# A change to a kernel

A Trainium2 kernel in raw Bass. Each change is traced through the code before it is run; then its result is given, and at the end why.

## The inputs

From the reference program:

~~~python
kernel_name = 'mk_recurrent_d2_jaxref_r8_7cdef3'
~~~

The reference program's inputs, by name, type and shape:

~~~text
L0_attn_batch: float32 [4, 1024, 128]
L0_attn_Wq: float32 [128, 128]
L0_attn_bq: float32 [128]
L0_attn_Wk: float32 [128, 128]
L0_attn_bk: float32 [128]
L0_attn_Wv: float32 [128, 128]
L0_attn_bv: float32 [128]
L0_attn_Wo: float32 [128, 128]
L0_attn_bo: float32 [128]
L0_ffn_ln1_w: float32 [128]
L0_ffn_ln1_b: float32 [128]
L0_ffn_ln2_w: float32 [128]
L0_ffn_ln2_b: float32 [128]
L0_ffn_conv_w: float32 [128, 1, 3]
L0_ffn_attn_w: float32 [128, 384]
L0_ffn_proj_w: float32 [128, 128]
L0_ffn_router_w: float32 [128, 4]
L0_ffn_expert_wv: float32 [4, 128, 1024]
L0_ffn_expert_proj: float32 [4, 512, 128]
L1_attn_w_qkv: float32 [384, 128]
L1_attn_w_proj: float32 [128, 128]
L1_ffn_Wqkv: float32 [6, 128, 3072]
L1_ffn_q_scale: float32 [6, 64]
L1_ffn_k_scale: float32 [6, 64]
L1_ffn_Wo: float32 [6, 1024, 128]
L1_ffn_ln_g: float32 [6, 128]
L1_ffn_ln_b: float32 [6, 128]
L1_ffn_W1: float32 [6, 128, 682]
L1_ffn_b1: float32 [6, 682]
L1_ffn_W2: float32 [6, 341, 128]
L1_ffn_b2: float32 [6, 128]
~~~

## The kernel

This version passes the check below. Parts that the changes do not touch are left out, as marked.

~~~python
from contextlib import ExitStack
from itertools import count
import numpy as np
import concourse.bass as bass
from concourse import mybir
ALU = mybir.AluOpType
ACT = mybir.ActivationFunctionType
# ... lines 8 to 13 stand in the diff
L = 1024
T = B * L
CH = 512
NCH = T // CH
NT = T // P
TILES = L // P
QUAD = 32
EPS = 1e-5
MASKED = -1e30
HEADS = 16
HD = C // HEADS
HG = 4
GROUPS = HEADS // HG
PRODUCTS = ((0, 0), (0, 1), (0, 2), (1, 0), (1, 1), (2, 0))
STACK = len(PRODUCTS) * HD
ROW_HALF = 64
SHIFT_ROW = 32
RING_CA = 3
STACK_LOADS = 16 * (4 * len(PRODUCTS) + 2)
E = 4
DFF = 512
LAYERS = 6
DH = 64
# ... lines 37 to 39 left out
WIN = 32
DI = int(C * 4 * 2 / 3)
DCH = [(o, min(P, DI - o)) for o in range(0, DI, P)]
QK_SCALE = 8.0
LEAST_SQUARE = 1e-24
LENGTH_SCALE = 1024.0
LOG_AND_EXP = "natural_log_exp_and_others"
FIRST_SEM = 150
class Stage:
    def __init__(self, nc, name):
        self.nc, self.name, self.ctx, self.sems = nc, name, ExitStack(), []
    def __enter__(self):
        return self
    def __exit__(self, kind, *rest):
        if kind is None and self.sems:
            self.nc.all_engine_barrier(sems_to_clear=range(FIRST_SEM, FIRST_SEM + len(self.sems)))
        self.ctx.close()
        return False
    def sem(self, name):
        number = FIRST_SEM + len(self.sems)
        self.sems.append(self.ctx.enter_context(self.nc.semaphore(f"{self.name}_{name}", num=number)))
        return self.sems[-1]
    def sb(self, name, shape, dt=F32):
        return self.ctx.enter_context(self.nc.sbuf_tensor(f"{name}_of_{self.name}", shape, dt))
class Chain:
    def __init__(self, eng, sem, n=0):
        self.eng, self.sem, self.n = eng, sem, n
    def __call__(self, ins):
        self.n += 1
        ins.then_inc(self.sem, 1)
        self.eng.wait_ge(self.sem, self.n)
def chunk(c):
    return slice(c * CH, (c + 1) * CH)
def load_constants(nc, pairs):
    with Stage(nc, "load") as st:
        loaded = st.sem("loaded")
        with nc.Block() as block:
            @block.sync
            def _(sp):
                for dst, src in pairs:
                    sp.dma_start(dst, src).then_inc(loaded, 16)
                sp.wait_ge(loaded, 16 * len(pairs))
NORM_GROUPS = (tuple(range(NCH // 2)), tuple(range(NCH // 2, NCH)))
def layernorm(nc, name, ps, k, src, dst, weight=None, bias=None, fetches=(), late_weight=False):
    with Stage(nc, name) as st:
        centred, square = st.sb("centred", [P, NT, P]), st.sb("square", [P, 2, CH])
        total, root = st.sb("total", [P, NT]), st.sb("root", [P, NT])
        turned, kept, squared, spread = (st.sem(n) for n in ("turned", "kept", "squared", "spread"))
        evened, rooted, inverted, scaled = (st.sem(n) for n in ("evened", "rooted", "inverted", "scaled"))
        late_scaled, backs, done = st.sem("late_scaled"), st.sem("backs"), st.sem("done")
# ... lines 90 to 99 left out
        with nc.Block() as block:
            @block.sync
            def _(sp):
                for to, of in fetches:
                    sp.dma_start(to, of).then_inc(fetched, 16)
                if fetches:
                    sp.wait_ge(fetched, 16 * len(fetches))
            @block.gpsimd
            def _(pool):
                for c in by_pool:
                    pool.wait_ge(inverted, 1 + (c in NORM_GROUPS[1]))
                    scale(nc.gpsimd, c).then_inc(scaled, 1)
            @block.tensor
            def _(pe):
                def turn(c):
                    if c >= 4:
                        pe.wait_ge(kept, c - 3)
                    for t in range(4):
                        a = c * CH + t * P
                        last = nc.tensor.matmul(ps[:, c % 4, t * P:(t + 1) * P], src[:, a:a + P], k["centre"][:, :],
                                                start=True, stop=True)
                    last.then_inc(turned, 1)
                def back(c):
# ... lines 123 to 129 left out
                        last = nc.tensor.transpose(ps[:, 4 + c % 4, t * P:(t + 1) * P], centred[:, 4 * c + t, :], k["ident"][:, :])
# ... lines 131 to 199 left out
    b, at = divmod(s, TILES)
    if at in TASKS_AT:
# ... lines 202 to 211 left out
        total, ratio = st.sb("total", [P, TILES]), st.sb("ratio", [P, 2, TILES])
        norm = st.sb("norm", [P, 1])
        task_ready, task_out = st.sem("task_ready"), st.sem("task_out")
        scored, topped, shifted, raised = (st.sem(n) for n in ("scored", "topped", "shifted", "raised"))
        ratios, weighed, turned, turned_out = (st.sem(n) for n in ("ratios", "weighed", "turned", "turned_out"))
        gathered, evened, chain = st.sem("gathered"), st.sem("evened"), st.sem("chain")
# ... lines 218 to 256 left out
                def turn(s):
                    pe.wait_ge(weighed, s + 1)
                    if s:
                        pe.wait_ge(turned_out, s)
                    for j in range(TILES):
                        last = nc.tensor.transpose(ps[:, 4 + j // 4, j % 4 * P:(j % 4 + 1) * P], prob[:, s % 3, j, :],
                                                   k["ident"][:, :])
                    last.then_inc(turned, 1)
                def gather(s):
                    pe.wait_ge(turned_out, s + 1)
                    if s % 4 == 0 and s:
                        pe.wait_ge(evened, s // 4)
                    for j in range(TILES):
                        last = nc.tensor.matmul(ps[:, 6, s % 4 * P:(s % 4 + 1) * P], v[:, s // TILES % 2, j, :],
                                                probT[:, s % 2, j, :], start=j == 0, stop=j == TILES - 1)
                    last.then_inc(gathered, 1)
# ... lines 273 to 305 left out
                def copy_out(s):
                    act.wait_ge(turned, s + 1)
                    if s >= 2:
                        act.wait_ge(gathered, s - 1)
                    nc.scalar.activation(probT[:, s % 2].rearrange("p j q -> p (j q)"),
                                         ps[:, 4:6, :].rearrange("p a n -> p (a n)"), ACT.Copy).then_inc(turned_out, 1)
# ... lines 312 to 370 left out
            def _(pool):
                clear_stacks(pool, nc, cleared, stacks, zeros)
                for s in range(NT):
                    pool.wait_ge(ratios, s + 1)
                    nc.gpsimd.tensor_tensor(prob[:, s % 3], prob[:, s % 3], ratio[:, s % 2].unsqueeze(2)
                                            .to_broadcast([P, TILES, P]), ALU.mult).then_inc(weighed, 1)
def causal_convolution(nc, taps, h, out):
    with Stage(nc, "conv") as st:
        chain = st.sem("chain")
# ... lines 380 to 383 left out
            def _(dve):
                link = Chain(dve, chain)
                link(nc.vector.tensor_scalar(ov, hv, taps[:, 2:3], None, ALU.mult))
                for back in (1, 2):
                    link(nc.vector.scalar_tensor_tensor(out=ov[:, :, back:], in0=hv[:, :, :L - back],
                                                        scalar=taps[:, 2 - back:3 - back], in1=ov[:, :, back:],
                                                        op0=ALU.mult, op1=ALU.add))
def causal_stacks(nc, ctx, name):
    sb = lambda n, shape: ctx.enter_context(nc.sbuf_tensor(f"{n}_of_{name}", shape, BF16))
    return [(sb(f"queries{s}", [P, HG // 2, L]), sb(f"keys{s}", [P, HG // 2, L])) for s in range(RING_CA)], sb("zeros", [2, L])
def clear_stacks(pool, nc, cleared, stacks, zeros):
    link = Chain(pool, cleared)
# ... lines 396 to 399 left out
        for half in (SHIFT_ROW, ROW_HALF + SHIFT_ROW):
# ... lines 401 to 403 left out
    for to, dram, side in zip(stacks[slot], (q_parts, k_parts), range(2)):
# ... lines 405 to 421 left out
        turned, valued = st.sem("turned"), st.sem("valued")
        high, rested, middle, low = (st.sem(n) for n in ("high", "rested", "middle", "low"))
        stored, v_out, fetched = [st.sem(f"stored{n}") for n in range(4)], st.sem("v_out"), st.sem("fetched")
# ... lines 425 to 502 left out
                def add(i):
                    pool.wait_ge(turned, i + 1)
                    pool.wait_ge(bank_used, i + 1)
                    nc.gpsimd.tensor_tensor(value[:, i % 2, :], value[:, i % 2, :], sine[:, i % 2, :], ALU.add).then_inc(valued, 1)
# ... lines 507 to 561 left out
def causal_attention(nc, name, ps, k, q_parts, k_parts, totals, inverses, vtok, stacks, zeros, proj, out, residual):
    scale = float(1.0 / np.sqrt(HD))
    with Stage(nc, name) as st:
        prob = st.sb("prob", [P, 2, HG, CH])
        values = st.sb("values", [P, 2, TILES, HG, QUAD])
        summed = st.sb("summed", [P, 2, 2, CH])
# ... lines 568 to 571 left out
        rows = st.sb("rows", [2 * HG, L], BF16)
        cleared, copied = st.sem("cleared"), st.sem("copied")
        loaded, placed = ([st.sem(f"{n}{s}") for s in range(RING_CA)] for n in ("loaded", "placed"))
# ... lines 575 to 577 left out
        scored, raised, weighed, acc_out = (st.sem(n) for n in ("scored", "raised", "weighed", "acc_out"))
# ... lines 579 to 582 left out
        def place_of(n, pieces, width):
            if pieces == 4:
                return pair[:, n % 2, n // 2 * width:(n // 2 + 1) * width]
            return pair[:, n, 0:width] if pieces == 2 else lone[:, 0:width]
        with nc.Block() as block:
# ... lines 588 to 806 left out
            def _(dve):
                pairs, lones = count(), count()
                negate, reduced = Chain(dve, negated), [0, 0]
                def maximum(m):
                    first, pieces = MAXIMA[m % NM]
                    width = strip(first // HG)[2]
                    to = top[:, first // HG:, :].rearrange("p s h -> p (s h)")[:, first % HG:first % HG + pieces]
                    if pieces == 1:
                        n = next(lones)
                        dve.wait_ge(lone_ready, n + 1)
                        nc.vector.reduce_max(to, lone[:, 0:width], AX_X).then_inc(lone_used, 1)
# ... lines 818 to 821 left out
                    if pieces == 2:
                        nc.vector.reduce_max(to, pair[:, :, 0:width], AX_X).then_inc(pair_used, 1)
                    else:
                        nc.vector.reduce_max(to.rearrange("p (j e) -> p e j", e=2),
                                             pair[:, :, 0:2 * width].rearrange("p e (j n) -> p e j n", n=width),
                                             AX_X).then_inc(pair_used, 1)
                    reduced[1] = n + 1
                def make_rows():
                    dve.wait_ge(lone_used, reduced[0])
                    dve.wait_ge(pair_used, reduced[1])
                    half = TILES // 2
# ... lines 833 to 841 left out
                def mix(b, half):
                    n = next(lones)
                    dve.wait_ge(lone_ready, n + 1)
                    at = slice(b * L + half * CH, b * L + (half + 1) * CH)
                    if residual is not None:
                        nc.vector.tensor_tensor(out[:, at], lone[:, :], residual[:, at], ALU.add).then_inc(lone_used, 1)
                    else:
                        nc.vector.tensor_copy(out[:, at], lone[:, :]).then_inc(lone_used, 1)
                    dve.wait_ge(lone_used, n + 1)
                    dve.sem_inc(done, 1)
# ... lines 852 to 872 left out
                        if i == ROWS_UNIT and G + 1 < ALL:
                            make_rows()
                        for slot in range(2):
                            between(G, i, slot)
# ... lines 877 to 896 stand in the diff
                link(nc.vector.tensor_tensor(logits[:, :, :], logits[:, :, :],
                                             best[:, :].unsqueeze(2).to_broadcast([P, NT, E]), ALU.is_equal))
                link(nc.vector.tensor_copy(mask[:, :, 0], logits[:, :, 0]))
                link(nc.vector.tensor_copy(taken[:, :], logits[:, :, 0]))
# ... lines 901 to 1005 stand in the diff
        copied, loaded, scaled = st.sem("copied"), st.sem("loaded"), st.sem("scaled")
        half = C // 2
        xv = x[:, :].rearrange("p (b t) -> p b t", b=B)
        ov = out[:, :].rearrange("p (b t) -> p b t", b=B)
        with nc.Block() as block:
            @block.scalar
            def _(act):
                nc.scalar.activation(out[0:half, :], x[0:half, :], ACT.Copy).then_inc(copied, 1)
                act.wait_ge(copied, 1)
            @block.vector
            def _(dve):
                nc.vector.tensor_copy(ov[half:, :, 1:], xv[half:, :, :L - 1]).then_inc(loaded, 1)
                nc.vector.memset(ov[half:, :, 0:1], 0.0).then_inc(loaded, 1)
                for n in range(4):
                    by = scales[:, n // 2, :].unsqueeze(1).to_broadcast([P, TILES, DH])
                    nc.vector.tensor_tensor(rope[:, n], rope[:, n], by, ALU.mult).then_inc(scaled, 1)
                dve.wait_ge(scaled, 4)
                dve.wait_ge(loaded, 2)
# ... lines 1024 to 1033 left out
def layers(nc, ps, k, w, xs, cur, fetches, w1, w2, b1, small, next_fetches):
    units = [(c, f) for c in range(NCH) for f in range(NCHUNKS)]
    LATE = FIRST_ROOTS[2][0]
    HALF = C // 2
    with Stage(nc, "layer") as st:
# ... lines 1039 to 1047 left out
        top, total = st.sb("top", [P, HEADS]), st.sb("total", [P, 2, HEADS])
# ... lines 1049 to 1053 left out
        q_turned, k_turned, scored = st.sem("q_turned"), st.sem("k_turned"), st.sem("scored")
        p_turned, weighed, projected = st.sem("p_turned"), st.sem("weighed"), st.sem("projected")
        q_squared, k_squared, logged = st.sem("q_squared"), st.sem("k_squared"), st.sem("logged")
        q_out, k_out, raised = st.sem("q_out"), st.sem("k_out"), st.sem("raised")
        p_out, o_out, v_out = st.sem("p_out"), st.sem("o_out"), st.sem("v_out")
        q_parts, k_parts, summed = st.sem("q_parts"), st.sem("k_parts"), st.sem("summed")
        guarded, inverted, topped = st.sem("guarded"), st.sem("inverted"), st.sem("topped")
        shifted, totalled, evened = st.sem("shifted"), st.sem("totalled"), st.sem("evened")
        over, added = st.sem("over"), st.sem("added")
# ... lines 1063 to 1067 left out
        tokens = lambda t: slice(t * P, (t + 1) * P)
        whole = lambda t, at: t[:].rearrange("p s h d -> p (s h d)")[:, at * CH:(at + 2) * CH].rearrange("p (s n) -> p s n", s=2)
        centred = part[:].rearrange("p s q h d -> p (s q h d)").rearrange("p (t n) -> p t n", n=P)
        squares, normed, gate, product = whole(sine, 0), whole(sine, 2), whole(square, 0), whole(square, 2)
        sums, norm_total, norm_root = st.sb("sums", [P, NT]), st.sb("norm_total", [P, NT]), st.sb("norm_root", [P, NT])
        lows, ups, turned, summed_up, centres = (st.sem(n) for n in ("lows", "ups", "turned", "summed_up", "centres"))
        squared, spread, norm_evened, norm_logged, norm_inverted = (st.sem(n) for n in ("squared", "spread", "norm_evened", "norm_logged", "norm_inverted"))
        norm_scaled, backs, outs = (st.sem(n) for n in ("norm_scaled", "backs", "outs"))
        lefts, gates, gelus, gated, net_summed, done = (st.sem(n) for n in ("lefts", "gates", "gelus", "gated", "net_summed", "done"))
# ... lines 1077 to 1079 left out
        def group_of(c):
            return [c in group for group in FIRST_ROOTS].index(True)
# ... lines 1082 to 1084 left out
        for sem, n in (
                (fetched, 16 * FETCHES), (next_in, 16 * NEXT), (q_made, NT), (k_made, NT), (v_made, NT), (q_turned, NT),
                (k_turned, NT), (scored, NT), (p_turned, NT), (weighed, NT), (projected, NT), (q_squared, NT), (k_squared, NT),
                (logged, NT), (q_out, NT), (k_out, NT), (raised, NT), (p_out, NT), (o_out, NT), (v_out, NT), (q_parts, 2 * NT),
                (k_parts, 2 * NT), (summed, 2 * NT), (guarded, NT), (inverted, NT), (topped, NT), (shifted, NT), (totalled, NT),
                (evened, NT), (over, NT), (added, NT), (q_rotated, 2 * NT), (k_rotated, 2 * NT), (q_scaled, NT), (k_scaled, NT),
# ... lines 1091 to 1108 left out
        with nc.Block() as block:
# ... lines 1110 to 1198 left out
                            nc.tensor.matmul(two_banks(SCORE_SLOT)[i * WIN:(i + 1) * WIN, h, :], k["ident_b"][rows, rows],
                                             w["band"][rows, int(t % TILES == 0 and i == 0), :], start=True, stop=False)
# ... lines 1201 to 1254 left out
                def turn(c):
                    reach(pe, l, lows, c + 1)
                    reach(pe, l, ups, c + 1)
                    reach(pe, l, centres, c)
                    for t in range(4):
                        a = c * CH + t * P
                        last = nc.tensor.transpose(ps[:, TURN_BANK, t * P:(t + 1) * P], xs[:, a:a + P], k["ident"][:, :])
                    last.then_inc(turned, 1)
                def back(c):
                    reach(pe, l, norm_scaled, c + 1)
                    reach(pe, l, outs, c)
                    for t in range(4):
                        last = nc.tensor.transpose(ps[:, BACK_BANK, t * P:(t + 1) * P], centred[:, 4 * c + t, :], k["ident"][:, :])
                    last.then_inc(backs, 1)
# ... lines 1269 to 1466 left out
                def add(t):
                    reach(dve, l, projected, t + 1)
                    nc.vector.tensor_tensor(cur[:, tokens(t)], cur[:, tokens(t)], two_banks(OUT_SLOT)[:, 0, 0:P], ALU.add).then_inc(added, 1)
# ... lines 1470 to 1528 left out
            def _(pool):
# ... lines 1530 to 1546 left out
                def up(c, again):
                    if again:
                        reach(pool, l, done, c + 1)
                    a, b = c * CH + (c * CH % L == 0), (c + 1) * CH
                    nc.gpsimd.tensor_copy(xs[HALF:, a:b], cur[HALF:, a - 1:b - 1]).then_inc(ups, 1)
                def norm_scale(c):
                    reach(pool, l, norm_inverted, group_of(c) + 1)
                    nc.gpsimd.tensor_tensor(centred[:, four(c), :], centred[:, four(c), :], norm_root[:, four(c)].unsqueeze(2)
                                            .to_broadcast([P, 4, P]), ALU.mult).then_inc(norm_scaled, 1)
# ... lines 1556 to 1561 left out
                for l in range(LAYERS):
# ... lines 1563 to 1572 left out
                    if l + 1 < LAYERS:
                        reach(pool, l, next_in, 16 * NEXT)
                        for n in range(4):
                            by = w["scales"][:, n // 2, :].unsqueeze(1).to_broadcast([P, TILES, DH])
                            nc.gpsimd.tensor_tensor(w["rope"][:, n], w["rope"][:, n], by, ALU.mult).then_inc(roped, 1)
# ... lines 1578 to 1585 left out
def gate_and_store(nc, ps, x, s, g, out):
    with Stage(nc, "end") as st:
        silus, products, sums, stored = (st.sem(n) for n in ("silus", "products", "sums", "stored"))
        with nc.Block() as block:
            @block.scalar
            def _(act):
                for c in range(NCH):
                    nc.scalar.activation(g[:, chunk(c)], g[:, chunk(c)], ACT.Silu).then_inc(silus, 1)
            @block.vector
            def _(dve):
                for c in range(NCH):
                    dve.wait_ge(silus, c + 1)
                    nc.vector.tensor_tensor(s[:, chunk(c)], s[:, chunk(c)], g[:, chunk(c)], ALU.mult).then_inc(products, 1)
                    dve.wait_ge(products, c + 1)
                    nc.vector.tensor_tensor(x[:, chunk(c)], x[:, chunk(c)], s[:, chunk(c)], ALU.add).then_inc(sums, 1)
            @block.sync
            def _(sp):
                for c in range(NCH):
                    sp.wait_ge(sums, c + 1)
                    sp.dma_start(out[:, chunk(c)], x[:, chunk(c)]).then_inc(stored, 16)
                sp.wait_ge(stored, 16 * NCH)
def build_program(nc, a, out):
    with ExitStack() as whole:
        def buffers(ctx, names):
            return {n: ctx.enter_context(nc.sbuf_tensor("sb_" + n, list(a[n].shape), a[n].dtype)) for n in names}
        def loads(tensors):
            return [(t[:], a[n]) for n, t in tensors.items()]
        ps = whole.enter_context(nc.psum_tensor("ps", [P, 8, CH], F32))
# ... lines 1614 to 1619 stand in the diff
            stacks, zeros = causal_stacks(nc, before, "ca")
            with ExitStack() as ctx:
                w = buffers(ctx, [n for n in a if n.startswith("ta_") and n != "ta_bv"])
                w["ta_bv"] = ctx.enter_context(nc.sbuf_tensor("sb_ta_bv", [P, P], F32))
# ... lines 1624 to 1628 left out
            with ExitStack() as ctx:
                vtok = ctx.enter_context(nc.sbuf_tensor("vtok0", [P, NT, P], F32))
                w = buffers(ctx, ["cq", "ck", "cv", "cqs", "cks", "cproj", "taps", "ln1"])
                with ExitStack() as inner:
                    h, mixed = (inner.enter_context(nc.sbuf_tensor(n, [P, T], F32)) for n in ("h0", "h_mixed"))
                    tables = buffers(inner, ["cos", "sin"])
                    layernorm(nc, "ln1", ps, k, cur, h, w["ln1"][:, 0:1], w["ln1"][:, 1:2], loads(w) + loads(tables), True)
                    causal_convolution(nc, w["taps"], h, mixed)
                    causal_inputs(nc, "ci0", ps, mixed, dict(q=w["cq"], k=w["ck"], v=w["cv"], q_swapped=w["cqs"],
                                                             k_swapped=w["cks"]), tables, q_parts, k_parts, vtok, stacks, zeros)
# ... lines 1639 to 1649 stand in the diff
                layernorm(nc, "ln3", ps, k, x, cur, fetches=loads(w))
                causal_inputs(nc, "ci1", ps, cur, dict(q=w["dq"], k=w["dk"], v=w["dv"]), None, q_parts, k_parts, vtok, stacks, zeros)
                causal_attention(nc, "ca1", ps, k, q_parts, k_parts, totals, inverses, vtok, stacks, zeros, w["dproj"], s, None)
        with ExitStack() as ctx:
            sb = lambda n, shape, dt=F32: ctx.enter_context(nc.sbuf_tensor(n, shape, dt))
# ... lines 1655 to 1669 left out
def constants():
    f, bf = np.float32, mybir.dt.np(BF16)
    c = {"ident": np.eye(P, dtype=f), "ident_b": np.eye(P).astype(bf), "centre": (np.eye(P) - 1.0 / C).astype(f)}
    at = np.arange(P)
    after = np.where(at[None, :] > at[:, None], MASKED, 0).astype(bf)
    in_half = lambda m: np.ascontiguousarray(np.tile(m.reshape(2, ROW_HALF, P).transpose(1, 0, 2), (2, 1, 1)))
    c["ident_2"], c["after_q2"], c["after_k2"] = in_half(c["ident_b"]), in_half(after), in_half(after.T)
    q, key = at % WIN, np.arange(DH) - WIN
# ... lines 1678 to 1683 stand in the diff
    c["cos"] = np.tile(np.cos(angle), (HEADS, 1)).astype(f)
    c["sin"] = np.tile(np.sin(angle) * sign, (HEADS, 1)).astype(f)
    half = np.arange(0, DH, 2, dtype=f)
    inv = (f(1.0) / f(10000.0) ** (half / f(DH))).astype(f)
# ... lines 1688 to 1697 left out
def lay_out(i):
    A = np.ascontiguousarray
    col = lambda v: A(v[:, None])
# ... lines 1701 to 1749 left out
~~~

## The check

Each version is built for the chip and then run in the instruction-level simulator with its race detector on. The run must end, and the outputs must be finite and agree with the reference within bounds. A version can fail by a data race, a semaphore race, a deadlock, NaN or inf, wrong values, a read of memory that it has not written, or a refusal by the build. The simulator fills memory that was never written with NaN and refuses most reads of bytes that still belong to an earlier tile. The race detector takes semaphore waits and drains, with what follows from them, as order. Queue order serves between TensorE's matmuls and transposes, except in the row-tile case below; on another engine it does not order a compute instruction's write after an earlier compute instruction's read, whatever the distance. It also counts as data races, when nothing orders them, two engines on one PSUM bank and 32-partition quadrant, reads included; two matmuls from different row tiles of one tiling mode into one bank and quadrant; and two Pool instructions in which different Q7 cores both read or both write the same 16 partitions, the cores being counted from each operand's start partition. A wait on an engine's compute instruction covers its earlier compute instructions. Most reads of SBUF or PSUM bytes last written under another tensor's name are refused, padding included.

## Change 1, to the kernel above

~~~diff
--- before.py
+++ after.py
@@ -8,6 +8,7 @@
 AX_X = mybir.AxisListType.X
 F32 = mybir.dt.float32
 BF16 = mybir.dt.bfloat16
+I32 = mybir.dt.int32
 P = 128
 C = 128
 B = 4
@@ -877,20 +878,244 @@
                 for step in FINISH.values():
                     finish(B - 1, *step)
                 dve.wait_ge(done, 2 * B)
-def route(nc, ps, router, h, mask):
-    with Stage(nc, "route") as st:
+HALVES = 2
+HALF_TILES = NT // HALVES
+BLOCKS = HALF_TILES + E - 1
+LOADS = tuple((o, min(4, BLOCKS - o)) for o in range(0, BLOCKS, 4))
+SLOTS = HALVES * BLOCKS
+RANK, BASE, ALIKE, ONE = slice(0, P), slice(P, 2 * P), slice(2 * P, 2 * P + HALVES * E), slice(2 * P + HALVES * E, 2 * P + HALVES * E + 1)
+FCH = DFF // P
+JOIN_AT = {BLOCKS + 7 + 4 * c: c for c in range(3)}
+JOIN_BY = {c: j for j, c in JOIN_AT.items()}
+def dispatched_experts(nc, ps, k, w, wv, wp, h, xa, s, x, sorted_in, sorted_out):
+    table, counted = w["dispatch"], w["counting"]
+    with Stage(nc, "moe") as st:
         logits, best, taken = st.sb("logits", [P, NT, E]), st.sb("best", [P, NT]), st.sb("taken", [P, NT])
-        scored, chain = st.sem("scored"), st.sem("chain")
+        mask, counts = st.sb("mask", [P, NT, E], BF16), st.sb("counts", [P, 1], BF16)
+        over = st.sb("over", [P, HALVES * E, HALF_TILES])
+        needed, starts, first_row = (st.sb(n, [P, HALVES, E]) for n in ("needed", "starts", "first_row"))
+        place, row = st.sb("place", [P, HALVES, HALF_TILES, E]), st.sb("row", [P, NT])
+        row_index = st.sb("row_index", [P, NT], I32)
+        reached, expert = st.sb("reached", [1, HALVES, BLOCKS, E - 1]), st.sb("expert", [1, SLOTS])
+        expert_index = st.sb("expert_index", [1, SLOTS], I32)
+        tokens, answers = st.sb("tokens", [P, NT, P]), st.sb("answers", [P, NT, P])
+        block_in, block_t = st.sb("block_in", [P, BLOCKS, P]), st.sb("block_t", [P, 2, 4, P])
+        block_out = st.sb("block_out", [P, 2, 4, P])
+        gate, act_v, act_t, total = (st.sb(n, [P, 2, CH]) for n in ("gate", "gated", "gated_t", "total"))
+        scored, masked, ranked, counted_up, chain = (st.sem(n) for n in ("scored", "masked", "ranked", "counted_up", "chain"))
+        turned, copied, rows_ready, experts_ready = (st.sem(n) for n in ("turned", "copied", "rows_ready", "experts_ready"))
+        scattered = [st.sem(f"scattered{g}") for g in range(HALVES)]
+        loaded = [st.sem(f"loaded{n}") for n in range(len(LOADS))]
+        block_turned, block_copied = st.sem("block_turned"), st.sem("block_copied")
+        gates, silus, gated, summed = (st.sem(n) for n in ("gates", "silus", "gated", "summed"))
+        act_turned, act_copied = st.sem("act_turned"), st.sem("act_copied")
+        out_copied, stored = st.sem("out_copied"), [st.sem(f"stored{n}") for n in range(2)]
+        answered = [st.sem(f"answered{n}") for n in range(2)]
+        backs, joined, raised, scaled, added = (st.sem(n) for n in ("backs", "joined", "raised", "scaled", "added"))
+        groups = [(g, n) for g in range(HALVES) for n in range(len(LOADS))]
+        PER_HALF = len(LOADS)
+        def group_of(j):
+            return j // BLOCKS * PER_HALF + j % BLOCKS // 4
+        def place_of(j):
+            return j % BLOCKS % 4
+        def last_of_group(j):
+            o, n = LOADS[j % BLOCKS // 4]
+            return j % BLOCKS == o + n - 1
+        def joined_before(q):
+            return sum(group_of(j) + 1 < q for j in JOIN_AT)
         with nc.Block() as block:
+            @block.sync
+            def _(sp):
+                def load(q):
+                    g, n = groups[q]
+                    o, size = LOADS[n]
+                    if n == 0:
+                        sp.wait_ge(scattered[g], 16 * HALF_TILES)
+                    if g:
+                        sp.wait_ge(block_turned, (g - 1) * PER_HALF + n + 1)
+                    rows = slice(o * P, (o + size) * P)
+                    sp.dma_start(block_in[:, o:o + size, :], sorted_in[g][rows, :].rearrange("(b p) c -> p b c", p=P))\
+                        .then_inc(loaded[n], 16)
+                def store(q):
+                    g, n = groups[q]
+                    o, size = LOADS[n]
+                    rows = slice(o * P, (o + size) * P)
+                    sp.wait_ge(out_copied, q + 1)
+                    sp.dma_start(sorted_out[g][rows, :].rearrange("(b p) c -> p b c", p=P), block_out[:, q % 2, 0:size, :])\
+                        .then_inc(stored[q % 2], 16)
+                for n in range(PER_HALF):
+                    load(n)
+                for q in range(len(groups)):
+                    store(q)
+                    if q < PER_HALF:
+                        load(PER_HALF + q)
+                for n in range(2):
+                    sp.wait_ge(stored[n], 16 * len(range(n, len(groups), 2)))
+            @block.gpsimd
+            def _(pool):
+                def scatter(t):
+                    pool.wait_ge(copied, t // 4 + 1)
+                    nc.gpsimd.indirect_dma_start(sorted_in[t // HALF_TILES][:, :], bass.IndirectOffsetOnAxis(ap=row_index[:, t:t + 1], axis=0),
+                                                 tokens[:, t, :], None).then_inc(scattered[t // HALF_TILES], 16)
+                def gather(t):
+                    nc.gpsimd.indirect_dma_start(answers[:, t, :], None, sorted_out[t // HALF_TILES][:, :],
+                                                 bass.IndirectOffsetOnAxis(ap=row_index[:, t:t + 1], axis=0))\
+                        .then_inc(answered[t // 4 % 2], 16)
+                pool.wait_ge(rows_ready, 1)
+                for t in range(NT):
+                    scatter(t)
+                for g in range(HALVES):
+                    for n in range(2):
+                        pool.wait_ge(stored[n], 16 * len(range(n, (g + 1) * PER_HALF, 2)))
+                    for t in range(g * HALF_TILES, (g + 1) * HALF_TILES):
+                        gather(t)
+                for n in range(2):
+                    pool.wait_ge(answered[n], 16 * NT // 2)
             @block.tensor
             def _(pe):
+                def turn(c):
+                    if c >= 4:
+                        pe.wait_ge(copied, c - 3)
+                    for t in range(4 * c, 4 * c + 4):
+                        last = nc.tensor.transpose(ps[:, 2 + c % 4, t % 4 * P:(t % 4 + 1) * P], h[:, t * P:(t + 1) * P], k["ident"][:, :])
+                    last.then_inc(turned, 1)
+                def turn_block(q):
+                    g, n = groups[q]
+                    pe.wait_ge(loaded[n], 16 * (g + 1))
+                    if q:
+                        pe.wait_ge(block_copied, q)
+                    if joined_before(q):
+                        pe.wait_ge(joined, joined_before(q))
+                    o, size = LOADS[n]
+                    for i in range(size):
+                        last = nc.tensor.transpose(ps[:, 4, i * P:(i + 1) * P], block_in[:, o + i, :], k["ident"][:, :])
+                    last.then_inc(block_turned, 1)
+                def up(j, e):
+                    pe.wait_ge(block_copied, group_of(j) + 1)
+                    if j >= 2:
+                        pe.wait_ge(gated, j - 1)
+                    of = block_t[:, group_of(j) % 2, place_of(j), :]
+                    for side in range(2):
+                        last = nc.tensor.matmul(ps[:, 2 * side + j % 2, :], of, wv[:, bass.ds(e, 1), side * DFF:(side + 1) * DFF]
+                                                .rearrange("p a n -> p (a n)"), start=True, stop=True)
+                    last.then_inc(gates, 1)
+                def turn_act(j):
+                    pe.wait_ge(gated, j + 1)
+                    if j:
+                        pe.wait_ge(act_copied, j)
+                    for f in range(FCH):
+                        last = nc.tensor.transpose(ps[:, 5, f * P:(f + 1) * P], act_v[:, j % 2, f * P:(f + 1) * P], k["ident"][:, :])
+                    last.then_inc(act_turned, 1)
+                def down(j, e):
+                    pe.wait_ge(act_copied, j + 1)
+                    q = group_of(j)
+                    if place_of(j) == 0 and q >= 2:
+                        pe.wait_ge(out_copied, q - 1)
+                    for f in range(FCH):
+                        last = nc.tensor.matmul(ps[:, 6 + q % 2, place_of(j) * P:(place_of(j) + 1) * P], act_t[:, j % 2, f * P:(f + 1) * P],
+                                                wp[:, bass.ds(e, 1), f, :].rearrange("p a n -> p (a n)"), start=f == 0, stop=f == FCH - 1)
+                    last.then_inc(summed, 1)
+                def back(c):
+                    pe.wait_ge(answered[c % 2], 16 * 4 * (c // 2 + 1))
+                    if c < len(JOIN_AT):
+                        pe.wait_ge(block_copied, group_of(JOIN_BY[c]) + 2)
+                    if c:
+                        pe.wait_ge(joined, c)
+                    for t in range(4 * c, 4 * c + 4):
+                        last = nc.tensor.transpose(ps[:, 4, t % 4 * P:(t % 4 + 1) * P], answers[:, t, :], k["ident"][:, :])
+                    last.then_inc(backs, 1)
                 for t in range(NT):
-                    last = nc.tensor.matmul(ps[:, 0, t * E:(t + 1) * E], h[:, t * P:(t + 1) * P], router[:, :],
-                                            start=True, stop=True)
+                    last = nc.tensor.matmul(ps[:, 0, t * E:(t + 1) * E], h[:, t * P:(t + 1) * P], w["router"][:, :], start=True, stop=True)
                 last.then_inc(scored, 1)
+                for c in range(NCH):
+                    turn(c)
+                pe.wait_ge(masked, 1)
+                flat = mask[:, :, :].rearrange("p t e -> p (t e)")
+                nc.tensor.matmul(ps[:, 6, 0:1], flat, table[:, ONE], start=True, stop=True).then_inc(ranked, 1)
+                nc.tensor.matmul(ps[:, 1, 0:P], table[:, RANK], flat, start=True, stop=False)
+                pe.wait_ge(counted_up, 1)
+                nc.tensor.matmul(ps[:, 7, 0:HALVES * E], counts[:, :].to_broadcast([P, P]), table[:, ALIKE], start=True, stop=True)\
+                    .then_inc(ranked, 1)
+                nc.tensor.matmul(ps[:, 1, 0:P], counts[:, :].to_broadcast([P, P]), table[:, BASE], start=False, stop=True)\
+                    .then_inc(ranked, 1)
+                pe.wait_ge(experts_ready, 1)
+                pe.wait_ge(copied, NCH)
+                turn_block(0)
+                at = {}
+                for j in range(SLOTS + 2):
+                    if j < SLOTS:
+                        at[j] = nc.tensor.value_load(expert_index[0:1, j:j + 1], min_val=0, max_val=E - 1)
+                        up(j, at[j])
+                        if place_of(j) == 1 and group_of(j) + 1 < len(groups):
+                            turn_block(group_of(j) + 1)
+                    if 0 <= j - 1 < SLOTS:
+                        turn_act(j - 1)
+                    if j - 2 >= 0:
+                        down(j - 2, at.pop(j - 2))
+                    if j in JOIN_AT:
+                        back(JOIN_AT[j])
+                for c in range(len(JOIN_AT), NCH):
+                    back(c)
+            @block.scalar
+            def _(act):
+                def copy(c):
+                    act.wait_ge(turned, c + 1)
+                    nc.scalar.activation(tokens[:, 4 * c:4 * c + 4, :], ps[:, 2 + c % 4, :].rearrange("p (t n) -> p t n", n=P),
+                                         ACT.Copy).then_inc(copied, 1)
+                def copy_block(q):
+                    size = LOADS[groups[q][1]][1]
+                    act.wait_ge(block_turned, q + 1)
+                    if q >= 2:
+                        act.wait_ge(gates, sum(LOADS[n][1] for _, n in groups[:q - 1]))
+                    nc.scalar.activation(block_t[:, q % 2, 0:size, :], ps[:, 4, 0:size * P].rearrange("p (t n) -> p t n", n=P),
+                                         ACT.Copy).then_inc(block_copied, 1)
+                def copy_act(j):
+                    act.wait_ge(act_turned, j + 1)
+                    if j >= 2:
+                        act.wait_ge(summed, j - 1)
+                    nc.scalar.activation(act_t[:, j % 2, :], ps[:, 5, :], ACT.Copy).then_inc(act_copied, 1)
+                def copy_out(q):
+                    size = LOADS[groups[q][1]][1]
+                    act.wait_ge(summed, sum(LOADS[n][1] for _, n in groups[:q + 1]))
+                    if q >= 2:
+                        act.wait_ge(stored[q % 2], 16 * (q // 2))
+                    nc.scalar.activation(block_out[:, q % 2, 0:size, :], ps[:, 6 + q % 2, 0:size * P].rearrange("p (t n) -> p t n", n=P),
+                                         ACT.Copy).then_inc(out_copied, 1)
+                def raise_total(c):
+                    act.wait_ge(joined, c + 1)
+                    nc.scalar.activation(total[:, c % 2, :], total[:, c % 2, :], ACT.Silu).then_inc(raised, 1)
+                for c in range(NCH):
+                    copy(c)
+                copy_block(0)
+                for j in range(SLOTS + 2):
+                    if j < SLOTS:
+                        act.wait_ge(gates, j + 1)
+                        if j >= 2:
+                            act.wait_ge(gated, j - 1)
+                        nc.scalar.activation(gate[:, j % 2, :], ps[:, j % 2, :], ACT.Silu).then_inc(silus, 1)
+                        if place_of(j) == 1 and group_of(j) + 1 < len(groups):
+                            copy_block(group_of(j) + 1)
+                    if 0 <= j - 1 < SLOTS:
+                        copy_act(j - 1)
+                    if j >= 2 and last_of_group(j - 2):
+                        copy_out(group_of(j - 2))
+                    if j in JOIN_AT:
+                        raise_total(JOIN_AT[j])
+                for c in range(len(JOIN_AT), NCH):
+                    raise_total(c)
             @block.vector
             def _(dve):
                 link = Chain(dve, chain)
+                def join(c):
+                    dve.wait_ge(backs, c + 1)
+                    if c >= 2:
+                        dve.wait_ge(added, c - 1)
+                    nc.vector.tensor_tensor(total[:, c % 2, :], xa[:, chunk(c)], ps[:, 5, :], ALU.add).then_inc(joined, 1)
+                def add(c):
+                    dve.wait_ge(raised, c + 1)
+                    nc.vector.tensor_tensor(total[:, c % 2, :], total[:, c % 2, :], s[:, chunk(c)], ALU.mult).then_inc(scaled, 1)
+                    dve.wait_ge(scaled, c + 1)
+                    nc.vector.tensor_tensor(x[:, chunk(c)], x[:, chunk(c)], total[:, c % 2, :], ALU.add).then_inc(added, 1)
                 dve.wait_ge(scored, 1)
                 link(nc.vector.tensor_copy(logits[:, :, :], ps[:, 0, 0:NT * E].rearrange("p (t e) -> p t e", e=E)))
                 link(nc.vector.reduce_max(best[:, :], logits[:, :, :], AX_X))
@@ -901,105 +1126,46 @@
                 for e in range(1, E):
                     link(nc.vector.tensor_tensor(mask[:, :, e], logits[:, :, e], taken[:, :], ALU.is_gt))
                     link(nc.vector.tensor_tensor(taken[:, :], taken[:, :], logits[:, :, e], ALU.max))
-def experts(nc, ps, k, wv, wp, h, mask, xa, s, x):
-    FCH = DFF // P
-    units = [(c, e, f) for c in range(NCH) for e in range(E) for f in range(FCH)]
-    PER = E * FCH
-    with Stage(nc, "moe") as st:
-        own = st.sb("own", [P, 2, E, CH])
-        gate, act_v, total = (st.sb(n, [P, 2, CH]) for n in ("gate", "gated", "total"))
-        spread, masked, gates, vals = (st.sem(n) for n in ("spread", "masked", "gates", "vals"))
-        silus, gated, summed = (st.sem(n) for n in ("silus", "gated", "summed"))
-        joined, raised, scaled, added = (st.sem(n) for n in ("joined", "raised", "scaled", "added"))
-        def mask_at(u):
-            c, e, f = units[u]
-            return E * (c + 1) + e if f == 1 and c + 1 < NCH else None
-        def total_at(u):
-            c, left = divmod(u, PER)
-            return c - 1 if left == 2 and c else None
-        with nc.Block() as block:
-            @block.tensor
-            def _(pe):
-                def spread_mask(n):
-                    c, e = divmod(n, E)
-                    if n >= 2:
-                        pe.wait_ge(masked, n - 1)
-                    for t in range(4):
-                        col = mask[:, c * 4 + t:c * 4 + t + 1, e]
-                        last = nc.tensor.matmul(ps[:, 6 + n % 2, t * P:(t + 1) * P], col.to_broadcast([P, P]),
-                                                k["ident_b"][:, :], start=True, stop=True)
-                    last.then_inc(spread, 1)
-                def down(u):
-                    c, e, f = units[u]
-                    pe.wait_ge(gated, u + 1)
-                    if u % PER == 0 and c >= 2:
-                        pe.wait_ge(joined, c - 1)
-                    nc.tensor.matmul(ps[:, 4 + c % 2, :], wp[:, e, f, :], act_v[:, u % 2, :], start=u % PER == 0,
-                                     stop=u % PER == PER - 1).then_inc(summed, 1)
-                for e in range(E):
-                    spread_mask(e)
-                for u, (c, e, f) in enumerate(units):
-                    if f == 0:
-                        pe.wait_ge(masked, E * c + e + 1)
-                    if u >= 2:
-                        pe.wait_ge(gated, u - 1)
-                    nc.tensor.matmul(ps[:, u % 2, :], wv[:, e, f * P:(f + 1) * P], own[:, c % 2, e, :],
-                                     start=True, stop=True).then_inc(gates, 1)
-                    nc.tensor.matmul(ps[:, 2 + u % 2, :], wv[:, e, DFF + f * P:DFF + (f + 1) * P], own[:, c % 2, e, :],
-                                     start=True, stop=True).then_inc(vals, 1)
-                    if mask_at(u):
-                        spread_mask(mask_at(u))
-                    if u:
-                        down(u - 1)
-                down(len(units) - 1)
-            @block.scalar
-            def _(act):
-                def raise_total(c):
-                    act.wait_ge(joined, c + 1)
-                    nc.scalar.activation(total[:, c % 2, :], total[:, c % 2, :], ACT.Silu).then_inc(raised, 1)
-                for u in range(len(units)):
-                    act.wait_ge(gates, u + 1)
-                    if u >= 2:
-                        act.wait_ge(gated, u - 1)
-                    nc.scalar.activation(gate[:, u % 2, :], ps[:, u % 2, :], ACT.Silu).then_inc(silus, 1)
-                    if total_at(u) is not None:
-                        raise_total(total_at(u))
-                raise_total(NCH - 1)
-            @block.vector
-            def _(dve):
-                def mask_tokens(n):
-                    c, e = divmod(n, E)
-                    dve.wait_ge(spread, n + 1)
-                    nc.vector.tensor_tensor(own[:, c % 2, e, :], h[:, chunk(c)], ps[:, 6 + n % 2, :],
-                                            ALU.mult).then_inc(masked, 1)
-                def join(c):
-                    dve.wait_ge(summed, PER * (c + 1))
-                    if c >= 2:
-                        dve.wait_ge(added, c - 1)
-                    nc.vector.tensor_tensor(total[:, c % 2, :], xa[:, chunk(c)], ps[:, 4 + c % 2, :],
-                                            ALU.add).then_inc(joined, 1)
-                for e in range(E):
-                    mask_tokens(e)
-                for u in range(len(units)):
-                    dve.wait_ge(silus, u + 1)
-                    dve.wait_ge(vals, u + 1)
-                    if u >= 2:
-                        dve.wait_ge(summed, u - 1)
-                    nc.vector.tensor_tensor(act_v[:, u % 2, :], gate[:, u % 2, :], ps[:, 2 + u % 2, :],
-                                            ALU.mult).then_inc(gated, 1)
-                    if mask_at(u):
-                        mask_tokens(mask_at(u))
-                    if total_at(u) is not None:
-                        join(total_at(u))
-                join(NCH - 1)
-            @block.gpsimd
-            def _(pool):
-                for c in range(NCH):
-                    pool.wait_ge(raised, c + 1)
-                    nc.gpsimd.tensor_tensor(total[:, c % 2, :], total[:, c % 2, :], s[:, chunk(c)], ALU.mult).then_inc(scaled, 1)
-                    pool.wait_ge(scaled, c + 1)
-                    nc.gpsimd.tensor_tensor(x[:, chunk(c)], x[:, chunk(c)], total[:, c % 2, :], ALU.add).then_inc(added, 1)
-                pool.wait_ge(added, NCH)
+                dve.sem_inc(masked, 1)
+                dve.wait_ge(ranked, 1)
+                nc.vector.tensor_copy(counts[:, :], ps[:, 6, 0:1]).then_inc(counted_up, 1)
+                dve.wait_ge(ranked, 2)
+                link(nc.vector.tensor_copy(needed[:, :, :], ps[:, 7, 0:HALVES * E].rearrange("p (g e) -> p g e", e=E)))
+                flat = needed[:, :, :].rearrange("p g e -> p (g e)")
+                link(nc.vector.tensor_tensor(over[:, :, :], flat.unsqueeze(2).to_broadcast([P, HALVES * E, HALF_TILES]),
+                                             counted[:, 0:HALF_TILES].unsqueeze(1).to_broadcast([P, HALVES * E, HALF_TILES]), ALU.is_gt))
+                link(nc.vector.reduce_sum(flat, over[:, :, :], AX_X))
+                link(nc.vector.memset(starts[:, :, 0], 0.0))
+                for e in range(1, E):
+                    link(nc.vector.tensor_tensor(starts[:, :, e], starts[:, :, e - 1], needed[:, :, e - 1], ALU.add))
+                link(nc.vector.tensor_scalar(first_row[:, :, :], starts[:, :, :], float(P), None, ALU.mult))
+                dve.wait_ge(ranked, 3)
+                link(nc.vector.tensor_tensor(place[:, :, :, :], ps[:, 1, 0:P].rearrange("p (g t e) -> p g t e", g=HALVES, e=E),
+                                             first_row[:, :, :].unsqueeze(2).to_broadcast([P, HALVES, HALF_TILES, E]), ALU.add))
+                places = place[:, :, :, :].rearrange("p g t e -> p (g t) e")
+                link(nc.vector.tensor_tensor(places, places, mask[:, :, :], ALU.mult))
+                link(nc.vector.reduce_sum(row[:, :], places, AX_X))
+                nc.vector.tensor_copy(row_index[:, :], row[:, :]).then_inc(rows_ready, 1)
+                for g in range(HALVES):
+                    blocks = counted[0:1, HALF_TILES:HALF_TILES + BLOCKS]
+                    link(nc.vector.tensor_tensor(reached[:, g, :, :], blocks.unsqueeze(2).to_broadcast([1, BLOCKS, E - 1]),
+                                                 starts[0:1, g, 1:].unsqueeze(1).to_broadcast([1, BLOCKS, E - 1]), ALU.is_ge))
+                link(nc.vector.reduce_sum(expert[:, :], reached[:, :, :, :].rearrange("p g b e -> p (g b) e"), AX_X))
+                nc.vector.tensor_copy(expert_index[:, :], expert[:, :]).then_inc(experts_ready, 1)
+                for j in range(SLOTS):
+                    dve.wait_ge(silus, j + 1)
+                    dve.wait_ge(gates, j + 1)
+                    if j >= 2:
+                        dve.wait_ge(act_turned, j - 1)
+                    nc.vector.tensor_tensor(act_v[:, j % 2, :], gate[:, j % 2, :], ps[:, 2 + j % 2, :], ALU.mult).then_inc(gated, 1)
+                    if j in JOIN_AT:
+                        join(JOIN_AT[j])
+                    if j - 1 in JOIN_AT:
+                        add(JOIN_AT[j - 1])
+                for c in range(len(JOIN_AT), NCH):
+                    join(c)
+                    add(c)
+                dve.wait_ge(added, NCH)
 NCHUNKS = len(DCH)
 def shift_tokens(nc, x, out, rope, scales):
     with Stage(nc, "shift") as st:
@@ -1614,6 +1780,8 @@
         k = buffers(whole, CONSTANTS)
         x, s, cur = (whole.enter_context(nc.sbuf_tensor(n, [P, T], F32)) for n in ("x", "s", "cur"))
         q_parts, k_parts = (nc.dram_tensor(n, [3, C, T], BF16).ap() for n in ("q_parts", "k_parts"))
+        sorted_in, sorted_out = ([nc.dram_tensor(f"{n}{g}", [BLOCKS * P, C], F32).ap() for g in range(HALVES)]
+                                 for n in ("sorted_in", "sorted_out"))
         totals, inverses = (nc.dram_tensor(n, [HEADS, L], F32).ap() for n in ("totals", "inverses"))
         with ExitStack() as before:
             k = dict(k, **buffers(before, CAUSAL))
@@ -1639,11 +1807,11 @@
                 causal_attention(nc, "ca0", ps, k, q_parts, k_parts, totals, inverses, vtok, stacks, zeros, w["cproj"], cur, cur)
             with ExitStack() as ctx:
                 h = ctx.enter_context(nc.sbuf_tensor("h1", [P, T], F32))
-                mask = ctx.enter_context(nc.sbuf_tensor("mask", [P, NT, E], BF16))
-                w = buffers(ctx, ["wv", "wp", "router", "ln2"])
-                layernorm(nc, "ln2", ps, k, cur, h, w["ln2"][:, 0:1], w["ln2"][:, 1:2], loads(w), True)
-                route(nc, ps, w["router"], h, mask)
-                experts(nc, ps, k, w["wv"], w["wp"], h, mask, cur, s, x)
+                w = buffers(ctx, ["wv", "wp", "router", "ln2", "dispatch", "counting"])
+                clear = [(to.rearrange("(b p) c -> b p c", p=P), a["blank"].unsqueeze(0).to_broadcast([BLOCKS, P, P]))
+                         for to in sorted_in]
+                layernorm(nc, "ln2", ps, k, cur, h, w["ln2"][:, 0:1], w["ln2"][:, 1:2], loads(w) + clear, True)
+                dispatched_experts(nc, ps, k, w, w["wv"], w["wp"], h, cur, s, x, sorted_in, sorted_out)
             with ExitStack() as ctx:
                 vtok = ctx.enter_context(nc.sbuf_tensor("vtok1", [P, NT, P], F32))
                 w = buffers(ctx, ["dq", "dk", "dv", "dproj"])
@@ -1678,6 +1846,15 @@
     seen = (key[None, :] <= q[:, None]) & (key[None, :] >= q[:, None] - WIN)
     band = np.stack([seen, seen & (key >= 0)[None, :]], 1)
     c["band"] = np.tile(np.where(band, 0, MASKED)[:, :, None, :], (1, 1, PAIRS, 1)).reshape(P, 2, CH).astype(bf)
+    tile, expert = np.divmod(np.arange(NT * E), E)
+    half = tile // HALF_TILES
+    alike = (half[:, None] == half[None, :]) & (expert[:, None] == expert[None, :])
+    sums = np.zeros((P, HALVES * E), bool)
+    sums[np.arange(P), half * E + expert] = True
+    c["dispatch"] = np.concatenate([at[:, None] < at[None, :], alike & (tile[:, None] < tile[None, :]), sums, np.ones((P, 1), bool)], 1).astype(bf)
+    counting = np.concatenate([np.arange(HALF_TILES) * P, np.arange(BLOCKS)]).astype(f)
+    c["counting"] = np.tile(counting, (P, 1))
+    c["blank"] = np.zeros((P, P), f)
     inv = (1.0 / f(10000.0) ** (np.arange(0, HD, 2, dtype=f) / HD)).astype(f)
     angle = np.tile(np.arange(L, dtype=f)[None, :] * inv[:, None], (2, 1))
     sign = np.repeat(np.array([-1, 1], f), HD // 2)[:, None]
~~~

### Trace

1. The diff, hunk by hunk.
- Header: adds `I32`.
- `route` and `experts` are replaced by `dispatched_experts`. New are DRAM `sorted_in`/`sorted_out`, int32 `row_index` and `expert_index`, SBUF `tokens`, `answers`, `block_in`, `block_t`, `block_out`, `act_t`, and about 35 semaphores.
- `build_program`: declares four DRAM tensors, drops `mask`, adds `dispatch` and `counting`, and clears `sorted_in` during layernorm.
- `constants`: adds `dispatch`, `counting`, `blank`.

2. Constants by hand. T = 4096, NT = 32, HALF_TILES = 16, BLOCKS = 19, SLOTS = 38. LOADS = (0,4), (4,4), (8,4), (12,4), (16,3), so there are 10 groups. `JOIN_AT` = {26: 0, 30: 1, 34: 2}. `dispatch` is 128+128+8+1 = 265 columns, matching `ONE` = 264:265. `counting` has 16+19 = 35 columns, and the slices 0:16 and 16:35 match.

3. Are the routing banks ordered? Bank 0 takes the scores, and the DVE copies it after `scored`. `turn(c)` uses banks 2 to 5, and reuse waits for `copied` c-3. The count matmul uses bank 6; DVE reads it after `ranked` 1 and signals `counted_up`. PE then writes bank 7 and finishes the group in bank 1; DVE waits for `ranked` 2 and 3. The open group in bank 1 shares its bank with nothing. `pe.wait_ge(experts_ready, 1)` and `pe.wait_ge(copied, NCH)` order these reads before banks 0 to 7 are reused.

4. Are the indices in range and every row written? `over` counts n > 0, 128, 256 and so on, which is ceil(n/128). Four experts over 2048 tokens need at most 16+3 = 19 blocks. `expert` counts the starts of experts 1 to 3 that are at or below the block number, hence 0 to 3. Unused rows of `sorted_in` come from `blank`, loaded inside the layernorm stage. Its wait is on `16 * len(fetches)`, with a barrier after. Rows are distinct because the strict-lower rank, the earlier-tile base and the first row add up to one row per token; this meets the unique-index demand.

5. Block loads. `load(5)` waits for `scattered[1]` and `block_turned` 1, so `block_in` columns 0 to 3 were read and `loaded[0]` already stood at 16. PE then waits for 32. This closes for all n; no two loads in flight share a semaphore.

6. Main pipeline, trips j = 0, 1, 20. `up(j)` writes banks j%2 and 2+j%2 after `gated` j-1, which follows both the Silu and the DVE read of trip j-2. `turn_act(j)` writes bank 5 after `act_copied` j. `down` uses bank 6+q%2 after `out_copied` q-1. `act_v` is rewritten after `act_turned` j-1, `act_t` after `summed` j-1. `copy_block(q)` waits until the gates of groups 0 to q-2 are done, freeing `block_t[q%2]`. At j = 1, PE issues `turn_block(1)` after `block_copied` 1 and ACT copies afterwards. No cycle appears.

7. Stores. `copy_out(q)` waits for `stored[q%2]` at 16*(q//2), so stores of one parity are never in flight together. Pool's first waits are 48 and 32; store 5 cannot start before `stored[1]` reaches 32, nor store 6 before `stored[0]` reaches 48. Those waits are exact.

8. Gathers. Pool issues tiles 0 to 15 with no wait between them; chunks 0 and 2 both increment `answered[0]`. `back(0)` waits for 64. Can chunk 2's increments meet it before chunk 0 has landed? Nothing printed paces them, and the Trainium skill's page "DMA: Bandwidth & Descriptors" says two DMAs in flight on one semaphore can pass an intermediate wait early. Whether this detector separates DMAs of one Pool queue is not stated. It stands as a possible semaphore race.

9. Bank 4 around the joins. `turn_block(q)` and `back(c)` both write bank 4. `back(0)` at j = 26 waits for `block_copied` group_of(26)+2 = 8, so group 7 has been copied. `turn_block(8)` at j = 28 waits for `joined` 1 by `joined_before(8)` = 1. These guards assume that the join reads bank 4.

10. What does the join read? `back` writes `ps[:, 4, t % 4 * P:...]`, while `join` has `nc.vector.tensor_tensor(total[:, c % 2, :], xa[:, chunk(c)], ps[:, 5, :], ALU.add)`. Bank 5 belongs to `turn_act`/`copy_act`. So the join adds transposed activations of a block instead of the token answers. Is that bank at least quiet? At j = 26 PE issues `up(26)`, `turn_act(25)`, `down(24)`, `back(0)`; DVE issues gated 27, then waits for `backs` 1 and reads bank 5.

11. Against ACT: `copy_act(25)` reads bank 5 after `act_turned` 26. `back(0)` follows `down(24)`, which waits only for `act_copied` 25, so `backs` 1 does not cover `copy_act(25)`. `silus` 27 precedes `copy_act(25)` on ACT. Nothing orders the DVE read and that ACT read. The check counts two engines reading one bank and quadrant as a race, as the Trainium skill's page on PSUM also describes for hardware.

12. Against PE: `turn_act(26)` writes bank 5 after `gated` 27 and `act_copied` 26. DVE gave `gated` 27 before `join(0)`, and neither wait involves `joined`. PE's earlier `up(27)` waits for `block_copied` 8 and `gated` 26 only. The write and the DVE read are therefore unordered. `turn_block(8)` has the wait on `joined` 1, but it comes one trip later, at j = 28. The same holds at j = 30 and 34.

13. Tail: for c = 3 to 7 bank 5 is no longer rewritten, but `join` still reads old activations, so the values are wrong there on any schedule. The last `copy_act(37)` precedes `down(37)` and so `back(3)`, which orders the late joins.

14. Remaining places. `total[c%2]` is rewritten after `added` c-1. The `add` of chunk 0 at j = 27 waits for `raised` 1, which ACT gives at the end of its trip 26; this closes. The semaphores run from 150 to about 184, below 256.

15. Weighing. The bank 5 conflict of `join(0)` with `copy_act(25)` and `turn_act(26)` has no ordering edge in the printed code, on any schedule. Wrong values would follow but are compared only after the run. The `answered` wait is a weaker competitor, at nearly the same moment. The forecast is a data race in PSUM bank 5, reported at the first join.

Verdict before the run: it fails with a data race (chance of passing: 3 in 100).

### Result

The version failed with a semaphore race.

~~~text
SemaphoreRace: PE (I-14044) waits for semaphore $177 moe_answered0 >= 64, which can be met by Pool (I-12263) (incremented it to 16), Pool (I-12266) (incremented it to 32), Pool (I-12269) (incremented it to 48), Pool (I-12272) (incremented it to 64) and also by Pool (I-12287) (incremented it to 80), Pool (I-12290) (incremented it to 96), Pool (I-12293) (incremented it to 112), Pool (I-12296) (incremented it to 128): on hardware the wait may pass after either.
~~~

## Trying a fix

Step 8 named it: PE's wait for $177 at 64 is `back(0)`; chunk 0's gathers count to 64, and chunk 2's, to 128, can fill it. `answered1` has the same slip, so each chunk gets a semaphore. Step 10's bank 5 read in `join` is mended too.

~~~diff
--- before.py
+++ after.py
@@ -911,5 +911,5 @@
         act_turned, act_copied = st.sem("act_turned"), st.sem("act_copied")
         out_copied, stored = st.sem("out_copied"), [st.sem(f"stored{n}") for n in range(2)]
-        answered = [st.sem(f"answered{n}") for n in range(2)]
+        answered = [st.sem(f"answered{c}") for c in range(NCH)]
         backs, joined, raised, scaled, added = (st.sem(n) for n in ("backs", "joined", "raised", "scaled", "added"))
         groups = [(g, n) for g in range(HALVES) for n in range(len(LOADS))]
@@ -961,5 +961,5 @@
                     nc.gpsimd.indirect_dma_start(answers[:, t, :], None, sorted_out[t // HALF_TILES][:, :],
                                                  bass.IndirectOffsetOnAxis(ap=row_index[:, t:t + 1], axis=0))\
-                        .then_inc(answered[t // 4 % 2], 16)
+                        .then_inc(answered[t // 4], 16)
                 pool.wait_ge(rows_ready, 1)
                 for t in range(NT):
@@ -970,6 +970,6 @@
                     for t in range(g * HALF_TILES, (g + 1) * HALF_TILES):
                         gather(t)
-                for n in range(2):
-                    pool.wait_ge(answered[n], 16 * NT // 2)
+                for c in range(NCH):
+                    pool.wait_ge(answered[c], 16 * 4)
             @block.tensor
             def _(pe):
@@ -1017,5 +1017,5 @@
                     last.then_inc(summed, 1)
                 def back(c):
-                    pe.wait_ge(answered[c % 2], 16 * 4 * (c // 2 + 1))
+                    pe.wait_ge(answered[c], 16 * 4)
                     if c < len(JOIN_AT):
                         pe.wait_ge(block_copied, group_of(JOIN_BY[c]) + 2)
@@ -1111,5 +1111,5 @@
                     if c >= 2:
                         dve.wait_ge(added, c - 1)
-                    nc.vector.tensor_tensor(total[:, c % 2, :], xa[:, chunk(c)], ps[:, 5, :], ALU.add).then_inc(joined, 1)
+                    nc.vector.tensor_tensor(total[:, c % 2, :], xa[:, chunk(c)], ps[:, 4, :], ALU.add).then_inc(joined, 1)
                 def add(c):
                     dve.wait_ge(raised, c + 1)
~~~

Each of the eight semaphores receives only its chunk's four increments, so 64 means all four gathers landed. The stage grows from 34 to 40 semaphores, 150 to 189. The join now reads bank 4, which `block_copied` and `joined` already guard at trips 26, 30 and 34 and in the tail. A fault in later numbers or left-out lines remains the main risk. Chance of passing: 86 in 100.

The patched version stopped with an error in the simulator.

~~~text
RuntimeError: Attempt to update semaphore #159 ln3_backs but it's being used by a software dma
~~~

### A second try, on top of the first

The run shows the first fault gone: the simulator got past `moe` into `ln3`, and another fault that the race hid now shows. Every stage numbers its semaphores from 150. In `moe`, `scattered0` is the tenth, so #159, and Pool's `indirect_dma_start` increments it by software DMA. In `ln3`, `backs` is also the tenth, and PE updates it. The clearing barrier between them does not release the number from the software DMA. #160, `scattered1` and then `done` of `ln3`, has the same clash, and so have 177 to 184, `answered0` to `answered7`, with larger later stages such as `layer`. This repair gives these ten semaphores numbers that no engine updates in any stage. A second counter from 232 does so for both lists; reordering inside `moe` would still meet the later stages. A second barrier clears them.

~~~diff
--- before.py
+++ after.py
@@ -47,7 +47,8 @@
 LOG_AND_EXP = "natural_log_exp_and_others"
 FIRST_SEM = 150
+FIRST_POOL_SEM = 232
 class Stage:
     def __init__(self, nc, name):
-        self.nc, self.name, self.ctx, self.sems = nc, name, ExitStack(), []
+        self.nc, self.name, self.ctx, self.sems, self.pool_sems = nc, name, ExitStack(), [], []
     def __enter__(self):
         return self
@@ -55,4 +56,6 @@
         if kind is None and self.sems:
             self.nc.all_engine_barrier(sems_to_clear=range(FIRST_SEM, FIRST_SEM + len(self.sems)))
+        if kind is None and self.pool_sems:
+            self.nc.all_engine_barrier(sems_to_clear=range(FIRST_POOL_SEM, FIRST_POOL_SEM + len(self.pool_sems)))
         self.ctx.close()
         return False
@@ -61,4 +64,8 @@
         self.sems.append(self.ctx.enter_context(self.nc.semaphore(f"{self.name}_{name}", num=number)))
         return self.sems[-1]
+    def pool_sem(self, name):
+        number = FIRST_POOL_SEM + len(self.pool_sems)
+        self.pool_sems.append(self.ctx.enter_context(self.nc.semaphore(f"{self.name}_{name}", num=number)))
+        return self.pool_sems[-1]
     def sb(self, name, shape, dt=F32):
         return self.ctx.enter_context(self.nc.sbuf_tensor(f"{name}_of_{self.name}", shape, dt))
@@ -905,5 +912,5 @@
         scored, masked, ranked, counted_up, chain = (st.sem(n) for n in ("scored", "masked", "ranked", "counted_up", "chain"))
         turned, copied, rows_ready, experts_ready = (st.sem(n) for n in ("turned", "copied", "rows_ready", "experts_ready"))
-        scattered = [st.sem(f"scattered{g}") for g in range(HALVES)]
+        scattered = [st.pool_sem(f"scattered{g}") for g in range(HALVES)]
         loaded = [st.sem(f"loaded{n}") for n in range(len(LOADS))]
         block_turned, block_copied = st.sem("block_turned"), st.sem("block_copied")
@@ -911,5 +918,5 @@
         act_turned, act_copied = st.sem("act_turned"), st.sem("act_copied")
         out_copied, stored = st.sem("out_copied"), [st.sem(f"stored{n}") for n in range(2)]
-        answered = [st.sem(f"answered{c}") for c in range(NCH)]
+        answered = [st.pool_sem(f"answered{c}") for c in range(NCH)]
         backs, joined, raised, scaled, added = (st.sem(n) for n in ("backs", "joined", "raised", "scaled", "added"))
         groups = [(g, n) for g in range(HALVES) for n in range(len(LOADS))]
~~~

The ten software DMA semaphores take 232 to 241, and the other thirty of `moe` take 150 to 179, so `backs` of `ln3` meets a number that only engines updated. The largest stage, `layer`, likely ends well below 232, though some of its lines are left out. The risks are a reserved number in the new range and a numerical fault later in the run; both weigh moderately. Chance of passing: 76 in 100.

The patched version passed the check.

The run confirms the two semaphore changes together; it was not made on a chip. The patch cures the race and gives up no overlap between gathers. It also keeps the software DMA numbers apart, as the simulator demands, at the cost of one clearing barrier; no run shows whether a chip would suffer from the shared numbers. The bank 5 hunk was never tested alone. The last forecast is wrong that #159 is "a number that only engines updated": it is now `loaded0`, which SP's `dma_start` increments. That `layer` ends below 232 was a guess at left-out lines. Nothing in the printed code checks `FIRST_POOL_SEM` against a stage that grows.

## Why change 1 failed

The deciding rule is in the first message and in the Trainium skill's page "DMA: Bandwidth & Descriptors": two DMAs in flight on one semaphore can satisfy an intermediate wait early, and only the full count proves landing. Before the change, `experts` issued no DMA, so the stage had no such wait. A chip would be harmed too: that page reports stale data on trn2 from this pattern, and here `back(0)` could transpose unlanded rows of `answers`.

The second rule comes from the simulator's refusal: a semaphore that is being used by a software DMA may not be updated by an engine, and the stage's clearing barrier does not end that use. It bears on the numbering, not on the race.

The trace in hindsight. Step 15 went wrong. It ranked the `answered` wait as "a weaker competitor, at nearly the same moment". The order was decidable: `join(0)` starts with `dve.wait_ge(backs, c + 1)`, and `back(0)` gives that increment only after its wait on `answered[0]`. The wait is therefore met before any bank 5 read by the join.

Step 8 had the pair, the count and the right page, then left it open whether the detector separates DMAs of one Pool queue. The check's ban on semaphore races, together with that page's warning on shared semaphores, was enough.

The bank 5 fault of steps 10 to 13 is real in the printed code, but no run reported it, so its own outcome is not run. The patched version reads bank 4 and does not have it.

Step 14 counted the numbers only against 256. It did not ask which stage uses a number again after a software DMA, and the second run stopped there.

To carry over. Where batches of DMAs share a semaphore, check that each intermediate wait cannot be filled by a later batch. The later increments are safe when they are ordered after that wait, or after the increments that it counts. When two faults are found, follow the waits to see which is met first. Where stages reuse semaphore numbers, check also what kind of instruction updated each number before.
